# A change to a kernel

A Trainium2 kernel in Tile for eight cores. Each change is traced through the code before it is run; then its result is given, and at the end why.

## The inputs

From the reference program:

~~~python
kernel_name = 'mk_flamingo_gated_d1_seqx_r4_3dceea'
~~~

The reference program's inputs, by name, type and shape, before any split over the cores:

~~~text
x: bfloat16 [2, 1024, 256]
ctx_1024: bfloat16 [2, 64, 256]
g_xattn: bfloat16 [1]
g_ffn: bfloat16 [1]
L0_xattn_Wq: bfloat16 [256, 16, 64]
L0_xattn_bq: bfloat16 [16, 64]
L0_xattn_Wk: bfloat16 [256, 16, 64]
L0_xattn_bk: bfloat16 [16, 64]
L0_xattn_Wv: bfloat16 [256, 16, 64]
L0_xattn_bv: bfloat16 [16, 64]
L0_xattn_Wo: bfloat16 [16, 64, 256]
L0_xattn_bo: bfloat16 [256]
L0_ffn_W_gate_router: bfloat16 [256, 8]
L0_ffn_expert_bias: bfloat16 [8]
L0_ffn_Wg: bfloat16 [8, 256, 192]
L0_ffn_Wu: bfloat16 [8, 256, 192]
L0_ffn_Wd: bfloat16 [8, 192, 256]
L0_ffn_Wg_s: bfloat16 [256, 192]
L0_ffn_Wu_s: bfloat16 [256, 192]
L0_ffn_Wd_s: bfloat16 [192, 256]
~~~

## The kernel

This version passes the check below.

~~~python
import concourse.bass as bass
import concourse.tile as tile
from concourse import mybir
from concourse.libnrt import PhysicalAddress
from concourse.replica_groups import get_dma_mask_from_physical, logical_to_physical_core_id
from concourse.masks import make_identity
BF = mybir.dt.bfloat16
F16 = mybir.dt.float16
F32 = mybir.dt.float32
ACT = mybir.ActivationFunctionType
OP = mybir.AluOpType
AX = mybir.AxisListType
TIE = 2.0 ** -21
def input_shard_spec():
    return {
        "x": ("core_a", ("core_b", "hbm"), None),
        "ctx_1024": ("core_a", None, None),
    }
def _phys(arm, k):
    first = arm.logical - arm.logical % 8
    return logical_to_physical_core_id(first + k, arm.node_id_4, trn_type="TRN2")
def kernel(tc, ins, outs):
    nc = tc.nc
    out = outs[0]
    v, s, t, g, sy = nc.vector, nc.scalar, nc.tensor, nc.gpsimd, nc.sync
    x = ins["x"]
    ctx = ins["ctx_1024"]
    with (
        tc.sbuf_pool(name="w", bufs=1) as wp,
        tc.sbuf_pool(name="rot", bufs=3) as rp,
        tc.psum_pool(name="ps", bufs=6) as pp,
        tc.psum_pool(name="acc", bufs=1) as ap,
        nc.allow_non_contiguous_dma(reason="small rows"),
    ):
        def ld(eng, shape, src, name, dt=BF):
            tl = wp.tile(shape, dt, name=name)
            eng.dma_start(out=tl[:], in_=src)
            return tl
        def bank(dt=F32, n=512):
            return pp.tile([128, n], dt, name="mm")
        gath = [wp.tile([128, 8, 256], BF, name=f"gath{j}") for j in range(2)]
        yo = [wp.tile([128, 256], BF, name=f"yo{j}") for j in range(2)]
        pid = sy.partition_id()
        cc_cm = tc.collective(replica_groups=[list(range(8))], shared_outs=[gath[0][:], gath[1][:]], sems=2)
        cc = cc_cm.__enter__()
        def vecb(name, key):
            return ld(sy, [128, 1], ins[key][None, :].to_broadcast([128, 1]), name)
        order = tc.manual_schedule(engines={mybir.EngineType.PE, mybir.EngineType.Activation, mybir.EngineType.DVE,
                                            mybir.EngineType.Pool, mybir.EngineType.SP})
        order.__enter__()
        bkq = wp.tile([128, 128], BF, name="bkq")
        bvr = wp.tile([128, 128], BF, name="bvr")
        bo = wp.tile([128, 256], BF, name="bo")
        idf = wp.tile([128, 128], F16, name="idf")
        zz = wp.tile([128, 512], BF, name="zz")
        nhalf = wp.tile([128, 2], F32, name="nhalf")
        row0 = wp.tile([128, 128], BF, name="row0")
        kbd = [wp.tile([128, 4, 128], F16, name=f"kbd{i}") for i in range(2)]
        vbd = [wp.tile([128, 4, 128], F16, name=f"vbd{i}") for i in range(2)]
        v.memset(zz[:], 0.0)
        v.memset(nhalf[:], -0.5)
        v.memset(row0[:], 0.0)
        v.memset(bkq[:], 0.0)
        v.memset(row0[0:1, :], 1.0)
        for i in range(2):
            v.memset(kbd[i][:], 0.0)
        g.memset(idf[:], 0.0)
        for i in range(2):
            g.memset(vbd[i][:], 0.0)
        make_identity(nc, idf[:], nomemset=True)
        xs = ld(sy, [128, 2, 256], x[0].rearrange("(j p) d -> p j d", p=128), "xs")
        wkk = ins["L0_xattn_Wk"][:, :, :].rearrange("(p k) h f -> p k (h f)", k=2)
        wqq = ins["L0_xattn_Wq"][:, :, :].rearrange("(p k) h f -> p k (h f)", k=2)
        wk = []
        def half(l, name, src, i):
            l.append(ld(sy, [128, 2, 512], src[:, :, i * 512:(i + 1) * 512], f"{name}{i}"))
        wq = ld(sy, [128, 2, 1024], wqq, "wq")
        ctxs = ld(sy, [64, 256], ctx[0], "ctxs")
        for i, key in enumerate(("L0_xattn_bk", "L0_xattn_bq")):
            sy.dma_start(out=bkq[i * 8:(i + 1) * 8], in_=ins[key][:, :].rearrange("(c a) f -> c (a f)", a=2))
        half(wk, "wk", wkk, 0)
        half(wk, "wk", wkk, 1)
        def rstd(rs, mv):
            g.tensor_tensor(rs[:], mv, nhalf[:, 0:1], OP.pow)
        def ln_norm(src, m, r, name):
            xn = wp.tile([128, 256], F16, name=name)
            v.tensor_scalar(xn[:], src, m, r, OP.subtract, OP.mult)
            return xn
        def ln_T(xn, dst, eng):
            pt = bank(F16, 256)
            for k in range(2):
                t.transpose(pt[:, k * 128:(k + 1) * 128], xn[:, k::2], idf[:])
            eng(dst, pt[:].rearrange("p (k n) -> p k n", k=2))
        st1 = [wp.tile([128, 9], F32, name=f"st1{j}") for j in range(2)]
        st2 = [wp.tile([128, 9], F32, name=f"st2{j}") for j in range(2)]
        for st in st1 + st2:
            v.memset(st[:, 6:8], 0.0)
            v.memset(st[:, 8:9], 256 * 1e-5)
        mv1 = [wp.tile([128, 2], F32, name=f"mv1{j}") for j in range(2)]
        rs1 = [wp.tile([128, 1], F32, name=f"rs1{j}") for j in range(2)]
        idb = wp.tile([128, 128], BF, name="idb")
        xn1 = [None, None]
        v.bn_stats(st1[0][:, 0:6], xs[:, 0])
        v.tensor_copy(idb[:], idf[:])
        v.bn_aggr(mv1[0][:], st1[0][:])
        rstd(rs1[0], mv1[0][:, 1:2])
        v.bn_stats(st1[1][:, 0:6], xs[:, 1])
        v.bn_aggr(mv1[1][:], st1[1][:])
        rstd(rs1[1], mv1[1][:, 1:2])
        g.memset(bvr[:], 0.0)
        g.memset(bo[:], 0.0)
        wv = ld(sy, [128, 2, 1024], ins["L0_xattn_Wv"][:, :, :].rearrange("(p k) h f -> p k (h f)", k=2), "wv")
        sy.dma_start(out=bvr[0:8], in_=ins["L0_xattn_bv"][:, :].rearrange("(c a) f -> c (a f)", a=2))
        wo = ld(sy, [128, 8, 256], ins["L0_xattn_Wo"][:, :, :].rearrange("(c a) f d -> (a f) c d", a=2), "wo")
        gx = vecb("gx", "g_xattn")
        sy.dma_start(out=bo[0:1], in_=ins["L0_xattn_bo"][None, :])
        wr = ld(sy, [128, 2, 8], ins["L0_ffn_W_gate_router"][:, :].rearrange("(p k) e -> p k e", k=2), "wr")
        eb = ld(sy, [128, 8], ins["L0_ffn_expert_bias"][None, :].to_broadcast([128, 8]), "eb")
        wgs = ld(sy, [128, 2, 192], ins["L0_ffn_Wg_s"][:, :].rearrange("(p k) f -> p k f", k=2), "wgs")
        wus = ld(sy, [128, 2, 192], ins["L0_ffn_Wu_s"][:, :].rearrange("(p k) f -> p k f", k=2), "wus")
        wg = wp.tile([128, 2, 8, 192], BF, name="wg")
        wu = wp.tile([128, 2, 8, 192], BF, name="wu")
        for w_, key in ((wg, "L0_ffn_Wg"), (wu, "L0_ffn_Wu")):
            for k in range(2):
                if w_ is wu and k == 0:
                    gf = vecb("gf", "g_ffn")
                sy.dma_start(out=w_[:, k], in_=ins[key][:, :, :].rearrange("e (p k) f -> p k e f", k=2)[:, k])
        wds = ld(sy, [96, 2, 256], ins["L0_ffn_Wd_s"][:, :].rearrange("(p c) d -> p c d", c=2), "wds")
        wd = ld(sy, [128, 12, 256], ins["L0_ffn_Wd"][:, :, :].rearrange("e f d -> (e f) d").rearrange("(p c) d -> p c d", c=12), "wd")
        ebt = wp.tile([128, 8], F32, name="ebt")
        g.iota(ebt[:], pattern=[[1, 8]], base=0, channel_multiplier=0, allow_small_or_imprecise_dtypes=True)
        g.tensor_scalar(ebt[:], ebt[:], -TIE, 0.5, OP.mult, OP.add)
        def spin(n, w=512):
            p = bank()
            for _ in range(n):
                t.matmul(p[:, 0:w], zz[:, 0:128], zz[:, 0:w], start=True, stop=True)
        spin(8)
        def ctxproj(w_, c):
            p = bank(F32, 256)
            for i in range(4):
                for k in range(2):
                    t.matmul(p[:, i * 64:(i + 1) * 64], w_[:, k, (c + i) * 128:(c + i + 1) * 128], cT[:, k], start=i == 0 and k == 0, stop=False)
            return p
        def bias_mm(p, b_, r, n, stop):
            t.matmul(p, b_[:], idb[:, r:r + 1].to_broadcast([128, n]), start=False, stop=stop)
        def ctxbias(p, b_, c4):
            for i in range(4):
                bias_mm(p[:, i * 64:(i + 1) * 64], b_, 4 * c4 + i, 64, i == 3)
        def ctxcopy(p, bd, eng):
            pv = p[:].rearrange("p (c n) -> p c n", c=4)
            for hh in range(2):
                sl = slice(hh * 64, hh * 64 + 64)
                eng(bd[sl, :, sl], pv[sl])
        x1T = [wp.tile([128, 2, 128], F16, name=f"x1T{j}") for j in range(2)]
        def values_p(c4):
            p = ctxproj(wv, 4 * c4)
            ctxbias(p, bvr, c4)
            return p
        qT = [[wp.tile([128, 4, 128], F16, name=f"qT{j}{c4}") for c4 in range(2)] for j in range(2)]
        def queries(j, c4, parts=(0, 1, 2, 3), p=None, bias=True):
            if p is None:
                p = bank()
            for i in parts:
                for k in range(2):
                    t.matmul(p[:, i * 128:(i + 1) * 128], wq[:, k, (4 * c4 + i) * 128:(4 * c4 + i + 1) * 128], x1T[j][:, k], start=i == 0 and k == 0, stop=not bias and i == 3 and k == 1)
            if bias:
                for i in parts:
                    bias_mm(p[:, i * 128:(i + 1) * 128], bkq, 8 + 4 * c4 + i, 128, i == 3)
            return p
        def queries_e(j, c4, p, bias=False):
            if bias:
                b_ = bT[:, 4 * c4:4 * c4 + 4].unsqueeze(2).to_broadcast([128, 4, 128])
                v.tensor_tensor(qT[j][c4][:], p[:].rearrange("p (c n) -> p c n", c=4), b_, OP.add)
            else:
                s.copy(qT[j][c4][:].rearrange("p c n -> p (c n)"), p[:])
        u00, u01, u10, u11 = units = [(0, 0), (0, 1), (1, 0), (1, 1)]
        nm, S, E, P = {}, {}, {}, {}
        PT = [wp.tile([128, 8, 128], F16, name=f"PT{j}") for j in range(2)]
        def scores(u):
            j, c4 = u
            S[u] = bank()
            for i in range(4):
                c = c4 * 4 + i
                t.matmul(S[u][:, i * 128:(i + 1) * 128], qT[j][c4][:, i], kbd[c4][:, i], start=i == 0, stop=i == 3)
        def maxima(u):
            nm[u] = wp.tile([128, 8], BF, name=f"nm{u[0]}{u[1]}")
            v.tensor_reduce(nm[u][:], S[u][:].rearrange("p (h n) -> p h n", n=64), AX.X, OP.max, negate=True)
        def expo_p(u):
            t.matmul(S[u][:], idb[:], nm[u][:].unsqueeze(2).to_broadcast([128, 8, 64]), start=False, stop=True, skip_group_check=True)
        def expo_a(u):
            E[u] = wp.tile([128, 8, 64], F16, name=f"E{u[0]}{u[1]}")
            s.activation(E[u][:].rearrange("p h n -> p (h n)"), S[u][:], ACT.Exp, scale=0.125)
        sm = [[wp.tile([128, 8], F32, name=f"sm{j}{i}") for i in range(2)] for j in range(2)]
        rcs = [[wp.tile([128, 8], F16, name=f"rcs{j}{i}") for i in range(2)] for j in range(2)]
        def expo_s(u):
            E[u] = wp.tile([128, 8, 64], F16, name=f"E{u[0]}{u[1]}")
            for i in range(8):
                s.activation(E[u][:, i], S[u][:, i * 64:(i + 1) * 64], ACT.Exp, scale=0.125, accum_out=sm[u[0]][u[1]][:, i:i + 1])
        def sums(u, eng):
            eng.tensor_reduce(sm[u[0]][u[1]][:], E[u][:], AX.X, OP.add)
        def recip(u):
            with nc.allow_low_precision("softmax denominators in [1, 64]"):
                v.reciprocal(rcs[u[0]][u[1]][:], sm[u[0]][u[1]][:])
        def norm(u, eng):
            P[u] = wp.tile([128, 8, 64], F16, name=f"P{u[0]}{u[1]}")
            eng.tensor_tensor(P[u][:], E[u][:], rcs[u[0]][u[1]][:].unsqueeze(2).to_broadcast([128, 8, 64]), OP.mult)
        def norm2(u, engs):
            P[u] = []
            for i, (eng, sl) in enumerate(zip(engs, (slice(0, 6), slice(6, 8)))):
                n = sl.stop - sl.start
                pt = wp.tile([128, n, 64], F16, name=f"P{u[0]}{u[1]}{i}")
                eng.tensor_tensor(pt[:], E[u][:, sl], rcs[u[0]][u[1]][:, sl].unsqueeze(2).to_broadcast([128, n, 64]), OP.mult)
                P[u] += [pt[:, i:i + 2].rearrange("p h n -> p (h n)") for i in range(0, n, 2)]
        def probsT(u, eng):
            j, c4 = u
            p = bank(F16, 512)
            for i in range(4):
                if isinstance(P[u], list):
                    src = P[u][i]
                else:
                    src = P[u][:, 2 * i:2 * i + 2].rearrange("p h n -> p (h n)")
                t.transpose(p[:, i * 128:(i + 1) * 128], src, idf[:])
            eng(PT[j][:, 4 * c4:4 * c4 + 4].rearrange("p c n -> p (c n)"), p[:])
        att = [ap.tile([128, 256], F32, name=f"a{j}") for j in range(2)]
        def attn_bias(j):
            t.matmul(att[j][:], row0[:], bo[:], start=True, stop=False)
        def attn(u):
            j, c4 = u
            for i in range(4):
                c = 4 * c4 + i
                t.matmul(att[j][:], PT[j][:, c], nW[:, c], start=False, stop=c == 7)
        nW = wp.tile([128, 8, 256], F16, name="nW")
        def valout(c2, eng):
            valout_e(c2, valout_p(c2), eng)
        def valout_p(c2):
            p = bank()
            for i in range(2):
                t.matmul(p[:, i * 256:(i + 1) * 256], vbd[c2 // 2][:, 2 * (c2 % 2) + i], wo[:, 2 * c2 + i], start=True, stop=True)
            return p
        def valout_e(c2, p, eng):
            eng(nW[:, 2 * c2:2 * c2 + 2].rearrange("p i n -> p (i n)"), p[:])
        tgx = wp.tile([128, 1], F32, name="tgx")
        tgf = wp.tile([128, 1], F32, name="tgf")
        x1 = [wp.tile([128, 256], F32, name=f"xr{j}") for j in range(2)]
        x2T = [wp.tile([128, 2, 128], F16, name=f"x2T{j}") for j in range(2)]
        def resid_a(j):
            v.scalar_tensor_tensor(x1[j][:], att[j][:], tgx[:], xs[:, j], OP.mult, OP.add)
            st = st2[j]
            mv = rp.tile([128, 2], F32, name="mv")
            rs = rp.tile([128, 1], F32, name="rs")
            v.bn_stats(st[:, 0:6], x1[j][:])
            v.bn_aggr(mv[:], st[:])
            rstd(rs, mv[:, 1:2])
            return mv, rs
        def resid_b(j, st):
            mv, rs = st
            return ln_norm(x1[j][:], mv[:, 0:1], rs[:], f"xn2{j}")
        def logits(j):
            pr = bank(F32, 8)
            for k in range(2):
                t.matmul(pr[:], x2T[j][:, k], wr[:, k], start=k == 0, stop=k == 1)
            th = rp.tile([128, 8], F32, name="th")
            s.activation(th[:], pr[:], ACT.Tanh, scale=0.5)
            return th
        rt = [{k: wp.tile([128, n], F32, name=f"{k}{j}") for k, n in (("sc", 8), ("sb", 8), ("m8", 8), ("mk", 8), ("den", 1))} for j in range(2)]
        def route_a(j, th):
            r = rt[j]
            v.scalar_tensor_tensor(r["sb"][:], th[:], 0.5, ebt[:], OP.mult, OP.add)
            v.tensor_scalar(r["sc"][:], th[:], 0.5, 0.5, OP.mult, OP.add)
            v.max(r["m8"][:], r["sb"][:])
        def route_b(j):
            r = rt[j]
            v.scalar_tensor_tensor(r["mk"][:], r["sb"][:], r["m8"][:, 1:2], r["sc"][:], OP.is_ge, OP.mult, accum_out=r["den"][:])
        def route_c(j):
            den = rt[j]["den"]
            v.tensor_scalar_add(den[:], den[:], 1e-20)
            v.reciprocal(den[:], den[:])
        def route_d(j):
            w16 = rp.tile([128, 8, 16], F16, name="w16")
            v.tensor_scalar(w16[:], rt[j]["mk"][:].unsqueeze(2).to_broadcast([128, 8, 16]), rt[j]["den"][:], None, OP.mult)
            return w16
        def weights(j, w16):
            pw = bank(F16, 128)
            t.transpose(pw[:], w16[:].rearrange("p e n -> p (e n)"), idf[:])
            wb = wp.tile([128, 128], F16, name=f"wb{j}")
            s.copy(wb[:], pw[:])
            return wb
        h = [[wp.tile([128, 512], F16, name=f"h{j}{c4}") for c4 in range(3)] for j in range(2)]
        hs = [wp.tile([96, 256], F16, name=f"hs{j}") for j in range(2)]
        sg = [[wp.tile([128, 512], F16, name=f"sg{j}{c4}") for c4 in range(3)] for j in range(2)]
        sh = {}
        def shared_p(j):
            p = bank()
            for q, w_ in enumerate((wgs, wus)):
                for c in range(2):
                    for k in range(2):
                        t.matmul(p[0:96, q * 256 + c * 128:q * 256 + (c + 1) * 128], w_[:, k, c::2], x2T[j][:, k], start=k == 0, stop=k == 1)
            ss = rp.tile([96, 256], F16, name="ss")
            s.activation(ss[:], p[0:96, 0:256], ACT.Silu)
            sh[j] = ss, p
        def shared_h(j):
            ss, p = sh[j]
            us = rp.tile([96, 256], F16, name="uss")
            s.copy(us[:], p[0:96, 256:512])
            g.tensor_tensor(hs[j][:], ss[:], us[:], OP.mult)
        def proj(j, w_, c4, parts=(0, 1, 2, 3), p=None):
            if p is None:
                p = bank()
            for i in parts:
                for k in range(2):
                    t.matmul(p[:, i * 128:(i + 1) * 128], w_[:, k].rearrange("p e f -> p (e f)")[:, 4 * c4 + i::12], x2T[j][:, k], start=k == 0, stop=k == 1)
            return p
        def gate(j, c4):
            s.activation(sg[j][c4][:], proj(j, wg, c4)[:], ACT.Silu)
        def weigh(j, c4, eng):
            o_ = h[j][c4][:].rearrange("p (c n) -> p c n", c=4)
            eng.tensor_tensor(o_, o_, wb[j][:].unsqueeze(1).to_broadcast([128, 4, 128]), OP.mult)
        def weigh_gate(j, c4, eng=v):
            o_ = sg[j][c4][:].rearrange("p (c n) -> p c n", c=4)
            eng.tensor_tensor(o_, o_, wb[j][:].unsqueeze(1).to_broadcast([128, 4, 128]), OP.mult)
        def up(j, c4):
            v.tensor_tensor(h[j][c4][:], sg[j][c4][:], pu[j, c4][:], OP.mult)
        def up_e(j, c4):
            us = rp.tile([128, 512], F16, name="us")
            s.copy(us[:], pu[j, c4][:])
            pu[j, c4] = us
        def upp(j, c4, parts=(0, 1, 2, 3)):
            pu[j, c4] = proj(j, wu, c4, parts, pu.get((j, c4)))
        pu = {}
        y = {}
        def down_s(j):
            y[j] = ap.tile([128, 256], F32, name=f"a{j}")
            for c in range(2):
                t.matmul(y[j][:], hs[j][:, c * 128:(c + 1) * 128], wds[:, c], start=c == 0, stop=False)
        def down(j, c4, parts=(0, 1, 2, 3)):
            for c in (4 * c4 + i for i in parts):
                t.matmul(y[j][:], h[j][c4][:, (c % 4) * 128:(c % 4 + 1) * 128], wd[:, c], start=False, stop=c == 11)
        def fin(j):
            v.scalar_tensor_tensor(yo[j][:], y[j][:], tgf[:], x1[j][:], OP.mult, OP.add)
        xn1[0] = ln_norm(xs[:, 0], mv1[0][:, 0:1], rs1[0][:], "xn10")
        ln_T(xn1[0], x1T[0][:], v.tensor_copy)
        xn1[1] = ln_norm(xs[:, 1], mv1[1][:, 0:1], rs1[1][:], "xn11")
        pc = bank(BF, 128)
        for k in range(2):
            t.transpose(pc[:, k * 64:(k + 1) * 64], ctxs[:, k::2], idb[0:64, 0:64])
        cT = wp.tile([128, 2, 64], BF, name="cT")
        s.copy(cT[:], pc[:].rearrange("p (k n) -> p k n", k=2))
        pb = bank(BF, 128)
        t.transpose(pb[:], bkq[:], idb[:])
        bT = wp.tile([128, 8], F32, name="bT")
        v.tensor_copy(bT[:], pb[:, 8:16])
        q = queries(0, 0, bias=False)
        queries_e(0, 0, q, bias=True)
        kp = [ctxproj(wk[0], 0), None]
        ctxbias(kp[0], bkq, 0)
        ctxcopy(kp[0], kbd[0], s.copy)
        ln_T(xn1[1], x1T[1][:], v.tensor_copy)
        kp[1] = ctxproj(wk[1], 0)
        ctxbias(kp[1], bkq, 1)
        ctxcopy(kp[1], kbd[1], v.tensor_copy)
        q = queries(0, 1)
        queries_e(0, 1, q)
        scores(u00)
        maxima(u00)
        q = queries(1, 0)
        scores(u01)
        queries_e(1, 0, q)
        maxima(u01)
        expo_p(u00)
        expo_a(u00)
        vp = [values_p(0), None]
        ctxcopy(vp[0], vbd[0], s.copy)
        q1 = queries(1, 1, (0, 1))
        expo_p(u01)
        expo_a(u01)
        vp[1] = values_p(1)
        ctxcopy(vp[1], vbd[1], s.copy)
        sums(u00, v)
        recip(u00)
        norm(u00, g)
        queries(1, 1, (2, 3), q1)
        valout(0, s.copy)
        valout(1, s.copy)
        sums(u01, v)
        recip(u01)
        norm2(u01, (v, g))
        scores(u10)
        valout(2, s.copy)
        probsT(u00, v.tensor_copy)
        valout(3, s.copy)
        probsT(u01, v.tensor_copy)
        attn_bias(0)
        maxima(u10)
        attn(u00)
        attn(u01)
        queries_e(1, 1, q1)
        s.activation(tgx[:], gx[:], ACT.Tanh)
        expo_p(u10)
        expo_s(u10)
        scores(u11)
        stt = [resid_a(0), None]
        maxima(u11)
        attn_bias(1)
        spin(4)
        expo_p(u11)
        expo_a(u11)
        dummy = wp.tile([128, 1], F32, name="dummy")
        s.activation(dummy[:], gx[:], ACT.Silu)
        xn2 = [resid_b(0, stt[0]), None]
        recip(u10)
        norm(u10, g)
        ln_T(xn2[0], x2T[0][:], v.tensor_copy)
        g.tensor_tensor(ebt[:], ebt[:], eb[:], OP.add)
        sums(u11, v)
        recip(u11)
        norm2(u11, (v, g))
        th = [logits(0), None]
        shared_p(0)
        gate(0, 0)
        shared_h(0)
        probsT(u10, v.tensor_copy)
        pg = proj(0, wg, 1, (0, 1))
        route_a(0, th[0])
        probsT(u11, v.tensor_copy)
        proj(0, wg, 1, (2, 3), pg)
        s.activation(sg[0][1][:], pg[:], ACT.Silu)
        route_b(0)
        route_c(0)
        w16 = [route_d(0), None]
        attn(u10)
        attn(u11)
        stt[1] = resid_a(1)
        upp(0, 0)
        wb = [weights(0, w16[0]), None]
        up_e(0, 0)
        weigh_gate(0, 0)
        up(0, 0)
        upp(0, 1)
        up_e(0, 1)
        gate(0, 2)
        xn2[1] = resid_b(1, stt[1])
        weigh_gate(0, 1)
        down_s(0)
        upp(0, 2, (0, 1))
        down(0, 0, (0, 1))
        ln_T(xn2[1], x2T[1][:], v.tensor_copy)
        down(0, 0, (2, 3))
        up(0, 1)
        upp(0, 2, (2, 3))
        up_e(0, 2)
        th[1] = logits(1)
        shared_p(1)
        shared_h(1)
        s.activation(tgf[:], gf[:], ACT.Tanh)
        route_a(1, th[1])
        weigh_gate(0, 2)
        down(0, 1)
        route_b(1)
        up(0, 2)
        gate(1, 0)
        route_c(1)
        w16[1] = route_d(1)
        upp(1, 0)
        down(0, 2)
        wb[1] = weights(1, w16[1])
        up(1, 0)
        weigh(1, 0, g)
        gate(1, 1)
        fin(0)
        gate(1, 2)
        weigh_gate(1, 1)
        upp(1, 1)
        up_e(1, 1)
        weigh_gate(1, 2)
        up(1, 1)
        upp(1, 2)
        up_e(1, 2)
        up(1, 2)
        down_s(1)
        for c4 in range(3):
            down(1, c4)
        fin(1)
        order.__exit__(None, None, None)
        of = out[:, :, :].rearrange("b s d -> (b s) d").rearrange("(r j p) d -> p r j d", p=128, j=2)
        for j in range(2):
            for arm in tc.SwitchCoreId([mybir.EngineType.Pool], n=512):
                rank = arm.logical % 8
                p0 = _phys(arm, 0)
                total = sum(bin(get_dma_mask_from_physical(_phys(arm, k), p0)).count("1") for k in range(1, 8))
                if rank == 0:
                    cc.wait_entry_barrier(synchronizes=[gath[j][:]])
                    cc.wait_inc(cc.sems[j], total, acquire=[gath[j][:]])
                else:
                    pa = PhysicalAddress.from_phys(p0)
                    cc.remote_dma(gath[j][:, rank], yo[j][:], remote_sem=cc.sems[j], pid=pa.pnc, routing_id=pa.rid,
                                  dma_engine_mask=get_dma_mask_from_physical(arm.pa.phys, p0))
        cc_cm.__exit__(None, None, None)
        for j in range(2):
            sy.dma_start(out=of[:, 0, j], in_=yo[j][:])
            sy.dma_start(out=of[:, 1:8, j], in_=gath[j][:, 1:8], cond=pid == 0)
~~~

## The check

Each version is built for the chip and then run in the instruction-level simulator with its race detector on. The run must end, and the outputs must be finite and agree with the reference within bounds. A version can fail by a data race, a semaphore race, a deadlock, NaN or inf, wrong values, a read of memory that it has not written, or a refusal by the build. The simulator fills memory that was never written with NaN and refuses most reads of bytes that still belong to an earlier tile. Tile gives a tile its slot at its first write; tiles of one tag take their slots in the order in which the code first writes them, while other ready work may be reordered; a deadlock over slots is found when the kernel is built.

## Change 1, to the kernel above

~~~diff
--- before.py
+++ after.py
@@ -116,8 +116,9 @@
         sy.dma_start(out=bo[0:1], in_=ins["L0_xattn_bo"][None, :])
         wr = ld(sy, [128, 2, 8], ins["L0_ffn_W_gate_router"][:, :].rearrange("(p k) e -> p k e", k=2), "wr")
         eb = ld(sy, [128, 8], ins["L0_ffn_expert_bias"][None, :].to_broadcast([128, 8]), "eb")
-        wgs = ld(sy, [128, 2, 192], ins["L0_ffn_Wg_s"][:, :].rearrange("(p k) f -> p k f", k=2), "wgs")
-        wus = ld(sy, [128, 2, 192], ins["L0_ffn_Wu_s"][:, :].rearrange("(p k) f -> p k f", k=2), "wus")
+        wgu = wp.tile([128, 2, 2, 192], BF, name="wgu")
+        for q, key in enumerate(("L0_ffn_Wg_s", "L0_ffn_Wu_s")):
+            sy.dma_start(out=wgu[:, :, q], in_=ins[key][:, :].rearrange("(p k) f -> p k f", k=2))
         wg = wp.tile([128, 2, 8, 192], BF, name="wg")
         wu = wp.tile([128, 2, 8, 192], BF, name="wu")
         for w_, key in ((wg, "L0_ffn_Wg"), (wu, "L0_ffn_Wu")):
@@ -125,7 +126,10 @@
                 if w_ is wu and k == 0:
                     gf = vecb("gf", "g_ffn")
                 sy.dma_start(out=w_[:, k], in_=ins[key][:, :, :].rearrange("e (p k) f -> p k e f", k=2)[:, k])
-        wds = ld(sy, [96, 2, 256], ins["L0_ffn_Wd_s"][:, :].rearrange("(p c) d -> p c d", c=2), "wds")
+        wds_src = ins["L0_ffn_Wd_s"][0:128, :]
+        wds = wp.tile([128, 2, 256], BF, name="wds")
+        wds_in = bass.AP(tensor=wds_src.tensor, offset=wds_src.offset, ap=[[256, 128], [64 * 256, 2], [1, 256]])
+        sy.dma_start(out=wds[:], in_=wds_in)
         wd = ld(sy, [128, 12, 256], ins["L0_ffn_Wd"][:, :, :].rearrange("e f d -> (e f) d").rearrange("(p c) d -> p c d", c=12), "wd")
         ebt = wp.tile([128, 8], F32, name="ebt")
         g.iota(ebt[:], pattern=[[1, 8]], base=0, channel_multiplier=0, allow_small_or_imprecise_dtypes=True)
@@ -286,23 +290,24 @@
             s.copy(wb[:], pw[:])
             return wb
         h = [[wp.tile([128, 512], F16, name=f"h{j}{c4}") for c4 in range(3)] for j in range(2)]
-        hs = [wp.tile([96, 256], F16, name=f"hs{j}") for j in range(2)]
+        hs = [wp.tile([128, 256], F16, name=f"hs{j}") for j in range(2)]
+        ss = [wp.tile([128, 256], F16, name=f"ss{j}") for j in range(2)]
+        for j in range(2):
+            g.memset(ss[j][0:64, 128:256], 0.0)
         sg = [[wp.tile([128, 512], F16, name=f"sg{j}{c4}") for c4 in range(3)] for j in range(2)]
         sh = {}
         def shared_p(j):
             p = bank()
-            for q, w_ in enumerate((wgs, wus)):
-                for c in range(2):
-                    for k in range(2):
-                        t.matmul(p[0:96, q * 256 + c * 128:q * 256 + (c + 1) * 128], w_[:, k, c::2], x2T[j][:, k], start=k == 0, stop=k == 1)
-            ss = rp.tile([96, 256], F16, name="ss")
-            s.activation(ss[:], p[0:96, 0:256], ACT.Silu)
-            sh[j] = ss, p
+            for c, w_ in enumerate((wgu[:, :, 0, 0:128], wgu[:, :, 1, 0:128], wgu[:, :, :, 128:192])):
+                for k in range(2):
+                    t.matmul(p[:, c * 128:(c + 1) * 128], w_[:, k], x2T[j][:, k], start=k == 0, stop=k == 1)
+            s.activation(ss[j][:, 0:128], p[:, 0:128], ACT.Silu)
+            s.activation(ss[j][64:128, 128:256], p[0:64, 256:384], ACT.Silu)
+            sh[j] = p
         def shared_h(j):
-            ss, p = sh[j]
-            us = rp.tile([96, 256], F16, name="uss")
-            s.copy(us[:], p[0:96, 256:512])
-            g.tensor_tensor(hs[j][:], ss[:], us[:], OP.mult)
+            us = rp.tile([128, 256], F16, name="uss")
+            s.copy(us[:], sh[j][:, 128:384])
+            g.tensor_tensor(hs[j][:], ss[j][:], us[:], OP.mult)
         def proj(j, w_, c4, parts=(0, 1, 2, 3), p=None):
             if p is None:
                 p = bank()
@@ -331,7 +336,7 @@
         def down_s(j):
             y[j] = ap.tile([128, 256], F32, name=f"a{j}")
             for c in range(2):
-                t.matmul(y[j][:], hs[j][:, c * 128:(c + 1) * 128], wds[:, c], start=c == 0, stop=False)
+                t.matmul(y[j][:], hs[j][c * 64:, c * 128:(c + 1) * 128], wds[c * 64:, c], start=c == 0, stop=False)
         def down(j, c4, parts=(0, 1, 2, 3)):
             for c in (4 * c4 + i for i in parts):
                 t.matmul(y[j][:], h[j][c4][:, (c % 4) * 128:(c % 4 + 1) * 128], wd[:, c], start=False, stop=c == 11)
~~~

### Trace

1. The diff in order.
 - Loads: `wgs` and `wus` ([128, 2, 192] each) become one `wgu` [128, 2, 2, 192], filled by two DMAs into `wgu[:, :, q]`.
 - `wds` grows from 96 to 128 partitions and is loaded through a hand-built `bass.AP`.
 - `hs` becomes [128, 256]. `ss` moves from pool `rot` to two `w` tiles, each with a Pool memset of `[0:64, 128:256]`.
 - `shared_p` has three column blocks of 128 in one bank and two Silu instructions, the second going from partitions 0..63 to 64..127.
 - `shared_h` copies `[:, 128:384]` and multiplies on Pool.
 - `down_s` slices partitions with `c * 64:`.

2. `wgu` load. For q=0 the destination `wgu[:, :, 0]` is [128, 2, 192], with k step 384 elements and a run of 192. The source `(p k) f -> p k f` has the same shape, with row 2p+k. For q=1 the start moves by 192 elements. The two DMAs fill disjoint bytes and together cover all 768 elements per partition. Dim 0 alone steps partitions. The old names `wgs` and `wus` have no remaining reader, since only `shared_p` used them.

3. `wds` load. Does the access pattern stay inside the source? The old load, 96 partitions with c=2, gives 192 rows of 256. The new pattern reads row p + 64c. At p=0, c=0 it reads row 0; at p=127, c=0, row 127; at p=0, c=1, row 64; at p=127, c=1, row 191. The last element is 191·256+255, the last of the tensor. Rows 64..127 are read twice, but this is the source, and the Trainium skill's DMA page allows a source to repeat (a broadcast). The destination `wds[:]` names each element once. The slice taken only for `.tensor` and `.offset` starts at row 0. The pattern is in bounds.

4. `shared_p` products. c=0 uses `wgu[:, :, 0, 0:128]`, so its output partition f is gate feature f in bank columns 0..127. c=1 uses the up weights, giving up features 0..127 in columns 128..255. c=2 uses `wgu[:, :, :, 128:192]`, whose `[:, k]` is [128, 2, 64] with steps 192 and 1. Its 128 columns are gate 128..191 and then up 128..191, so partitions 0..63 hold gate and 64..127 hold up, in columns 256..383.

5. Is the stationary operand with two free dims legal? Its partitions come from dim 0, step one row; the later dims are element steps in the row, 192 and 1, which the operand encoding carries. The kernel already gives matmul a moving operand with two free dims against a flat output: `nm[u][:].unsqueeze(2).to_broadcast([128, 8, 64])` into `S[u][:]`. That line is no proof for the stationary side. The element count is 2·64 = 128, equal to the output partitions. No printed rule refuses it; some build risk remains.

6. Accumulation flags. Each block runs k=0 with `start=True`, then k=1 with `stop=True`, before the next block starts. The start of c=1 clears bits over the bank, but block 0 is already finished and data stay. Only one group is open at a time. 384 fp32 columns take 1536 of the bank's 2048 bytes. One `bank()` per call is taken, in the same place as before, so the order of `mm` slots is unchanged.

7. Silu with a partition shift: `s.activation(ss[j][64:128, 128:256], p[0:64, 256:384], ACT.Silu)`. Input and output each cover 64 partitions, starting at 0 and 64, both quadrant boundaries, and both are 128 columns wide. Input and output have separate start addresses, so partition 64+m receives gate feature 128+m. The output is F16 in SBUF, so the PSUM rule on write width does not apply.

8. Coverage of `ss`. Is any byte read before it is written? The Pool multiply reads all of [128, 256]. Columns 0..127 come from the first Silu; partitions 64..127 of columns 128..255 from the second; partitions 0..63 of those columns from the memset. The memset is issued in the construction part, before `shared_h` on the same Pool queue. Here both accesses start at partition 0, so each Q7 core serves the same 16 partitions in both and reads its own zeros. Tile also tracks the tile's writers. No gap is left. Both `ss0` and `ss1` are distinct names in `w`, with no second use to overwrite them.

9. `us` is [128, 256]. Columns 0..127 take up features 0..127. Columns 128..255 hold raw gate on partitions 0..63 and up 128..191 on 64..127. The product is thus silu(gate)·up for features 0..127, zero times a finite gate in the unused quarter, and silu(gate)·up for 128..191. Pool reads SBUF only; the ScalarE copy does the PSUM read. `p` stays live through `sh[j]` until that copy, and a reader remains after both Silus.

10. `down_s`. c=0 contracts 128 partitions: `hs[0:, 0:128]` with `wds[0:, 0]`, rows 0..127. c=1 contracts partitions 64..127: `hs[64:, 128:256]`, feature 128+m at partition 64+m, with `wds[64:, 1]`, row (64+m)+64 = 128+m. The indices match, and all 192 features are counted once. Both operands start at partition 64, a legal row position for 64 rows.

11. Could the c=1 matmul collide with its neighbours in the bank of `y[j]`? The Trainium skill's PSUM page reports collisions between different row tiles of one tiling mode. Here the 64-row tile at 64 lies inside the rows that the preceding 128-row matmul and the following `down` matmuls occupy. It shares rows 64..127 with both neighbours, so they are not disjoint row groups that run together. Matmuls also start and complete in program order. `start=c == 0` opens the group and c=1 adds on all 128 output partitions, whose bits c=0 set.

12. Order and space. Engine queues keep their relative order, with one more ScalarE instruction per `shared_p` and two early Pool memsets that wait for nothing. `rot` loses 3·512 bytes per partition and `w` gains 2·512; `wgu` and `wds` take the same bytes per partition as before.

13. No step yields a fault. The riskiest new access is the shifted Silu write into `ss[j][64:128, 128:256]`, closed by the matching `hs[j][c * 64:, ...]` and `wds[c * 64:, c]`, row p+64. What remains is the build's view of the two-dim stationary operand. The forecast is a pass.

Verdict before the run: it passes the check (chance of passing: 83 in 100).

### Result

The version was refused by the build.

~~~text
AssertionError: matmul: the stationary operand (lhsT) lowers to [[768, 128], [192, 2], [1, 64]], which must be a [K, M] pattern with exactly one free dimension (got 3 dims including the partition dim); slice or rearrange lhsT so its free dims merge (the compiler back end: "RHS AP can only have one free dimension")
~~~

## Trying a fix

The build accepts a stationary operand with exactly one free dimension. The change stores `wgu` as [128, 2, 2, 192], so a partition row has 2·2·192 = 768 elements. In `shared_p`, `wgu[:, :, :, 128:192]` followed by `w_[:, k]` leaves 2 blocks of 64 elements, 192 apart: the message's `[[768, 128], [192, 2], [1, 64]]`. After 64 elements the step of 192 does not continue the run, so the dims cannot merge. The `w_` line of the third block sets it off; step 5 took this form as encodable. The repair can lay both 64-feature tails side by side. Doing so at the load keeps three column blocks and the zero quarter, whereas splitting the matmul would add instructions and output positions. The other stationary operands of the change have one free dimension.

~~~diff
--- before.py
+++ after.py
@@ -117,7 +117,9 @@
         wr = ld(sy, [128, 2, 8], ins["L0_ffn_W_gate_router"][:, :].rearrange("(p k) e -> p k e", k=2), "wr")
         eb = ld(sy, [128, 8], ins["L0_ffn_expert_bias"][None, :].to_broadcast([128, 8]), "eb")
-        wgu = wp.tile([128, 2, 2, 192], BF, name="wgu")
+        wgu = wp.tile([128, 2, 3, 128], BF, name="wgu")
         for q, key in enumerate(("L0_ffn_Wg_s", "L0_ffn_Wu_s")):
-            sy.dma_start(out=wgu[:, :, q], in_=ins[key][:, :].rearrange("(p k) f -> p k f", k=2))
+            wsrc = ins[key][:, :].rearrange("(p k) f -> p k f", k=2)
+            sy.dma_start(out=wgu[:, :, q], in_=wsrc[:, :, 0:128])
+            sy.dma_start(out=wgu[:, :, 2, q * 64:(q + 1) * 64], in_=wsrc[:, :, 128:192])
         wg = wp.tile([128, 2, 8, 192], BF, name="wg")
         wu = wp.tile([128, 2, 8, 192], BF, name="wu")
@@ -299,7 +301,7 @@
         def shared_p(j):
             p = bank()
-            for c, w_ in enumerate((wgu[:, :, 0, 0:128], wgu[:, :, 1, 0:128], wgu[:, :, :, 128:192])):
+            for c in range(3):
                 for k in range(2):
-                    t.matmul(p[:, c * 128:(c + 1) * 128], w_[:, k], x2T[j][:, k], start=k == 0, stop=k == 1)
+                    t.matmul(p[:, c * 128:(c + 1) * 128], wgu[:, k, c], x2T[j][:, k], start=k == 0, stop=k == 1)
             s.activation(ss[j][:, 0:128], p[:, 0:128], ACT.Silu)
             s.activation(ss[j][64:128, 128:256], p[0:64, 256:384], ACT.Silu)
~~~

Each `wgu[:, k, c]` is now 128 adjacent elements, one free dimension, with the same features on the same output partitions. The tile still has 768 elements per partition, and four loads cover them once: 2·2·128 plus 2·2·64. Two more DMAs join the SP queue, each with its own completion to wait for. The earlier refusal may have hidden one at `down_s`, whose operands start at partition 64; that is the main remaining risk. A pass is expected. Chance of passing: 86 in 100.

The patched version passed the check.

The pass confirms that the regrouped `wgu` builds and that the start at partition 64 in `down_s`, named as the main risk, holds in the check; the patched version was not run on a chip. The patch cures the fault for the check and keeps the three column blocks. It gives up the single load per weight: four DMAs fill `wgu` where the change had two. The code shows no other place to mend.

## Why change 1 failed

The deciding rule comes from the message: the stationary operand must have exactly one free dimension after its dims are merged. The first two blocks of the change satisfy it, each with a single run of 128. Before the change, the operand `w_[:, k, c::2]` did too, with step 2 and count 96, because gate and up lay in separate tiles and no operand spanned both.

On a chip. The build refuses this version, so no program exists and nothing reaches a chip.

The trace in hindsight. Step 5 went wrong. It asked the right question and derived the steps 192 and 1, then closed with "No printed rule refuses it; some build risk remains." It thus treated a missing rule as permission, after conceding that its example of a moving operand "is no proof for the stationary side". Its other support, that later dims are element steps in the row, covers operand addressing in general and not what the build accepts as weights.

The code offered a strong hint. Every stationary operand in the passing kernel has one free dimension, including strided ones such as `wgs` and `wus` through `w_[:, k, c::2]`, while patterns whose free dims do not merge appear in its matmuls only as moving operands. The Trainium skill's page on the TensorE also gives the weight a single column step, though only among the constraints of Fast Weight Load.

Step 13 carried the error on: "No step yields a fault" is false. It ranked the shifted Silu write as the riskiest new access, while the build refused the operand of step 5. Steps 7 and 10, on that write and on the operands that start at partition 64, hold in the patched version, which keeps both.

To carry over. When a change gives a matmul a new stationary operand, for instance a slice across two blocks of a packed weight tile, write out its free dims and check that they merge into one; a moving operand with two free dims in the same kernel is no evidence for the stationary side.
